# A change to a kernel

A Trainium2 kernel in Tile for eight cores. Each change is traced through the code before it is run; then its result is given, and at the end why.

## The inputs

From the reference program:

~~~python
kernel_name = 'mk_perceiver_d1_seqx_r4_1a2707'
~~~

The reference program's inputs, by name, type and shape, before any split over the cores:

~~~text
x: bfloat16 [4, 256, 256]
ctx_768: bfloat16 [4, 4096, 192]
L0_xattn_wq: bfloat16 [256, 256]
L0_xattn_bq: bfloat16 [256]
L0_xattn_wk: bfloat16 [256, 192]
L0_xattn_bk: bfloat16 [256]
L0_xattn_wv: bfloat16 [256, 192]
L0_xattn_bv: bfloat16 [256]
L0_xattn_wo: bfloat16 [256, 256]
L0_xattn_bo: bfloat16 [256]
L0_attn_w_qkv: bfloat16 [256, 768]
L0_attn_b_qkv: bfloat16 [768]
L0_attn_w_out: bfloat16 [256, 256]
L0_attn_b_out: bfloat16 [256]
L0_ffn_Wr: bfloat16 [256, 16]
L0_ffn_br: bfloat16 [16]
L0_ffn_W1: bfloat16 [16, 256, 1024]
L0_ffn_b1: bfloat16 [16, 1024]
L0_ffn_W2: bfloat16 [16, 1024, 256]
L0_ffn_b2: bfloat16 [16, 256]
~~~

## The kernel

This version passes the check below. Parts that the changes do not touch are left out, as marked.

~~~python
import numpy as np
import ml_dtypes
import concourse.bass as bass
import concourse.tile as tile
from concourse import mybir
BF = mybir.dt.bfloat16
F32 = mybir.dt.float32
AF = mybir.ActivationFunctionType
ALU = mybir.AluOpType
ALL = [list(range(8))]
EPS = 1e-5
SEL = 672
def input_shard_spec():
    b = ("core_a", "core_b")
    return {
        "x": (b, None, None),
        "ctx_768": (b, None, None),
        "L0_xattn_wq": ("hbm", None),
        "L0_xattn_bq": ("hbm",),
        "L0_xattn_wk": ("hbm", None),
        "L0_xattn_bk": ("hbm",),
# ... lines 22 to 32 stand in the diff
    c[:, 328:392] = np.abs(32 + q - key) <= 32
    return c
def _sels():
    out = np.zeros((2, 128, SEL), np.float32)
    for h in range(2):
        o = out[h]
        for s in range(160):
            half, d = (1 - h, s) if s < 32 else (h, s - 32)
            if s < 128:
                if d < 64:
                    o[half * 64 + d, s] = 1.0
                else:
                    o[half * 32 + d - 64, 128 + s] = 1.0
# ... lines 46 to 51 left out
        r = np.arange(64)
        o[r, 608 + (63 - r if h == 0 else r)] = 1.0
    return np.concatenate([out[0], out[1]], axis=1)
def kernel(tc, ins, outs):
    nc = tc.nc
    out = outs[0]
    v, act, pe, pool = nc.vector, nc.scalar, nc.tensor, nc.gpsimd
    bf = ml_dtypes.bfloat16
    cst_d = nc.inline_tensor(_consts().astype(bf), name="cst_d")
    sel_d = nc.inline_tensor(_sels().astype(bf), name="sel_d")
    g = lambda n: ins[n]
    from contextlib import ExitStack
    with ExitStack() as st:
        W = st.enter_context(tc.sbuf_pool(name="wp", bufs=1))
        S = st.enter_context(tc.sbuf_pool(name="sp", bufs=1))
        early = tc.sbuf_pool(name="early", bufs=1)
# ... lines 68 to 80 stand in the diff
        brow = W.tile([128, 128], BF, name="brow")
        b1n = W.tile([128, 128], BF, name="b1n")
        ctx_n = EP.tile([128, 32, 192], BF, name="ctx_n")
        ctx_v = g("ctx_768")[0].rearrange("(p k) d -> p k d", k=32)
        sel_all = EP.tile([128, 2 * SEL], BF, name="sel_all")
        wo_n = W.tile([128, 2, 256], BF, name="wo_n")
        wqkv = W.tile([128, 2, 768], BF, name="wqkv")
        wout = W.tile([128, 2, 256], BF, name="wout")
        wr_b = W.tile([128, 2, 16], BF, name="wr_b")
        bo_b = W.tile([128, 256], BF, name="bo_b")
        bout_b = W.tile([64, 256], BF, name="bout_b")
        br_b = W.tile([64, 16], BF, name="br_b")
        b2n = W.tile([128, 256], BF, name="b2n")
        W1a = W.tile([128, 12, 2, 1024], BF, name="W1a")
        W2a = W.tile([128, 12, 8, 256], BF, name="W2a")
        pool.memset(brow[:], 0.0)
        pool.memset(b2n[:], 0.0)
        eps_t = W.tile([128, 1], F32, name="eps_t")
        v.memset(eps_t[:], EPS)
        nc.sync.dma_start(out=x_t[:], in_=g("x")[0].rearrange("(h p) d -> p h d", p=128))
        act.dma_start(out=cst[:], in_=cst_d[:, :])
        nc.sync.dma_start(out=wq_n[:], in_=g("L0_xattn_wq")[:, :])
        act.dma_start(out=brow[0:1, :], in_=g("L0_xattn_bq")[:].rearrange("(r p) -> r p", p=128))
        act.dma_start(out=brow[1:2, :], in_=g("L0_xattn_bk")[:].rearrange("(r p) -> r p", p=128))
        act.dma_start(out=brow[2:4, :], in_=g("L0_xattn_bv")[:].rearrange("(r p) -> r p", p=128))
        act.dma_start(out=brow[4:10, :], in_=g("L0_attn_b_qkv")[:].rearrange("(r p) -> r p", p=128))
        nc.sync.dma_start(out=wk_n[:], in_=g("L0_xattn_wk")[:, :])
        nc.sync.dma_start(out=wv_n[:], in_=g("L0_xattn_wv")[:, :])
        for c in range(8):
            nc.sync.dma_start(out=ctx_n[:, 4 * c:4 * c + 4, :], in_=ctx_v[:, 4 * c:4 * c + 4, :])
        nc.sync.dma_start(out=sel_all[:], in_=sel_d[:, :])
        nc.sync.dma_start(out=wo_n[:], in_=g("L0_xattn_wo")[:, :].rearrange("(t p) d -> p t d", p=128))
        nc.sync.dma_start(out=wqkv[:], in_=g("L0_attn_w_qkv")[:, :].rearrange("(t p) d -> p t d", p=128))
        nc.sync.dma_start(out=wout[:], in_=g("L0_attn_w_out")[:, :].rearrange("(t p) d -> p t d", p=128))
        nc.sync.dma_start(out=wr_b[:], in_=g("L0_ffn_Wr")[:, :].rearrange("(t p) d -> p t d", p=128))
        nc.sync.dma_start(out=b1n[:], in_=g("L0_ffn_b1")[:, :].rearrange("e (m p) -> (e m) p", p=128))
        nc.sync.dma_start(out=b2n[0:16, :], in_=g("L0_ffn_b2")[:, :])
        nc.sync.dma_start(out=bo_b[:], in_=g("L0_xattn_bo")[:].unsqueeze(0).to_broadcast([128, 256]))
        nc.sync.dma_start(out=bout_b[:], in_=g("L0_attn_b_out")[:].unsqueeze(0).to_broadcast([64, 256]))
        nc.sync.dma_start(out=br_b[:], in_=g("L0_ffn_br")[:].unsqueeze(0).to_broadcast([64, 16]))
        W1s = [W1a[:, e] for e in range(12)]
        W2s = [W2a[:, e] for e in range(12)]
        def load_expert(e):
            nc.sync.dma_start(out=W1s[e], in_=g("L0_ffn_W1")[e].rearrange("(k p) h -> p k h", p=128))
            nc.sync.dma_start(out=W2s[e], in_=g("L0_ffn_W2")[e].rearrange("(m p) d -> p m d", p=128))
        for e in range(12):
            load_expert(e)
# ... lines 128 to 141 stand in the diff
            act.activation(out=r[:], in_=r[:], func=AF.Exp, scale=-0.5)
            return r
        def layernorm(src, n, dst, name):
            bs = S.tile([n, 6], F32, name=name + "_bs")
            mv = S.tile([n, 2], F32, name=name + "_mv")
            v.bn_stats(out=bs[:], in_=src)
            v.bn_aggr(out=mv[:], in_=bs[:])
            r = rstd_of(mv[:, 1:2].unsqueeze(1), n, 1, name + "_r")
            for d in (dst if isinstance(dst, (list, tuple)) else [dst]):
                v.tensor_scalar(out=d, in0=src, scalar1=mv[:, 0:1], scalar2=r[:, 0, :], op0=ALU.subtract, op1=ALU.mult)
        xh = EP.tile([128, 2, 256], BF, name="xh")
        bs1 = S.tile([128, 2, 6], F32, name="bs1")
        mv1 = S.tile([128, 2, 2], F32, name="mv1")
# ... lines 155 to 158 left out
        for h in range(2):
            v.tensor_scalar(out=xh[:, h, :], in0=x_t[:, h, :], scalar1=mv1[:, h, 0:1], scalar2=r1[:, h, :],
                            op0=ALU.subtract, op1=ALU.mult)
        bT_ps = misc([128, 128], BF)
        pe.transpose(out=bT_ps[:], in_=brow[:], identity=ident)
        bT = W.tile([128, 16], F32, name="bT")
        v.tensor_copy(out=bT[:], in_=bT_ps[:, 0:16])
        bTb = W.tile([128, 16], BF, name="bTb")
        v.tensor_copy(out=bTb[:], in_=bT_ps[:, 0:16])
        wq_ps = misc([128, 2, 128], BF)
        for k in range(2):
            pe.transpose(out=wq_ps[:, k, :], in_=wq_n[:, k * 128:(k + 1) * 128], identity=ident)
        wqT = EP.tile([128, 2, 128], BF, name="wqT")
        v.tensor_copy(out=wqT[:], in_=wq_ps[:])
        wkv_ps = misc([96, 4, 128], BF)
        for i, w in enumerate((wk_n, wv_n)):
            for k in range(2):
                pe.transpose(out=wkv_ps[:, 2 * i + k, :], in_=w[:, k * 96:(k + 1) * 96], identity=ident)
        wkvT = EP.tile([96, 4, 128], BF, name="wkvT")
        v.tensor_copy(out=wkvT[:], in_=wkv_ps[:])
        xT_ps = misc([128, 2, 256])
        first = True
        for k in range(2):
            for h in range(2):
                perm = flip if h == 0 else ident
                for base, d0, n in ((0, 0, 64), (128, 64, 32), (192, 96, 32)):
                    pe.matmul(xT_ps[:, k, base + h * n:base + h * n + n], lhsT=xh[:, h, k * 128:(k + 1) * 128],
                              rhs=perm[:, d0:d0 + n], start=True, stop=True)
        xT = EP.tile([128, 2, 256], BF, name="xT")
        v.tensor_copy(out=xT[:], in_=xT_ps[:])
# ... lines 189 to 200 stand in the diff
            t_ps = misc([96, 2, 4, 128], BF)
            for c in range(2):
                for kk in range(4):
                    pe.transpose(out=t_ps[:, c, kk, :], in_=ctx_n[:, gi * 4 + kk, c * 96:(c + 1) * 96], identity=ident)
            cT = EP.tile([96, 2, 512], BF, name="cT", bufs=2)
            v.tensor_copy(out=cT[:], in_=t_ps[:].rearrange("p c k n -> p c (k n)"))
            yield
            k_ps = misc([128, 512])
            for c in range(2):
                pe.matmul(k_ps[:], lhsT=wkvT[:, c, :], rhs=cT[:, c, :], start=(c == 0), stop=(c == 1))
            v.tensor_scalar(out=KT[:, gi * 512:(gi + 1) * 512], in0=k_ps[:], scalar1=bT[:, 1:2], scalar2=None, op0=ALU.add)
            yield
            v_ps = misc([128, 4, 128])
            for kk in range(4):
                for c in range(2):
                    pe.matmul(v_ps[:, kk, :], lhsT=cT[:, c, kk * 128:(kk + 1) * 128], rhs=wkvT[:, 2 + c, :],
                              start=(c == 0), stop=(c == 1))
# ... lines 218 to 261 stand in the diff
                p()
        def chain(*gens):
            for ge in gens:
                yield from ge
        for gi in range(2):
            for _ in proj(gi):
                pass
        def proj_rest():
            for gi in range(2, 8):
# ... lines 271 to 288 stand in the diff
                r = S.tile([128, 8, 1], F32, name="rA")
                v.reciprocal(out=r[:], in_=accX[:, :, 16:17])
                v.tensor_tensor(out=dst.rearrange("p (i d) -> p i d", d=16), in0=accX[:, :, 0:16],
# ... lines 292 to 345 stand in the diff
        q2T = W.tile([128, 2, 160], F32, name="q2T")
        k2T = W.tile([128, 2, 160], BF, name="k2T")
        def make_oT_E():
            op = misc([128, 2, 128])
            own = W.tile([128, 2, 256], BF, name="ownE")
            v.tensor_copy(out=own[:], in_=oE_all[:, bass.ds(bat, 2), :])
            for s in range(2):
                pe.matmul(op[:, s, :], lhsT=own[:, s, 0:128], rhs=sel[:, 0:128], start=True, stop=False)
                pe.matmul(op[:, s, :], lhsT=own[:, s, 128:256], rhs=sel[:, 128:256], start=False, stop=True)
            v.tensor_copy(out=oT[:, :, 0:128], in_=op[:])
        def make_oT_C():
            op = misc([128, 2, 32])
            own = W.tile([64, 2, 128], BF, name="ownC")
            v.tensor_copy(out=own[:], in_=oC_all[:, bass.ds(bat, 2), :])
            for s in range(2):
                pe.matmul(op[:, s, :], lhsT=own[:, s, :], rhs=sel[0:64, 256:288], start=True, stop=True)
            v.tensor_copy(out=oT[:, :, 128:160], in_=op[:])
        def make_x1(c0, n, name):
            p = misc([n, 256])
            pe.matmul(p[:], lhsT=sel[:, 288 + c0:288 + c0 + n], rhs=x_t[:, 0, :], start=True, stop=False)
            pe.matmul(p[:], lhsT=sel[:, 448 + c0:448 + c0 + n], rhs=x_t[:, 1, :], start=False, stop=False)
            for s in range(2):
                pe.matmul(p[:], lhsT=oT[:, s, c0:c0 + n], rhs=woT[:, s, :], start=False, stop=(s == 1))
            x1 = W.tile([n, 256], F32, name=name)
            v.tensor_tensor(out=x1[:], in0=p[:], in1=xb[0:n, :], op=ALU.add)
            return x1
        def transpose_x(src, n, dst):
            tp = misc([128, 2, n], BF)
            for k in range(2):
                pe.transpose(out=tp[:, k, :], in_=src[:, k * 128:(k + 1) * 128], identity=ident[0:n, 0:n])
            v.tensor_copy(out=dst, in_=tp[:])
        def qk(c0, n):
            for t in range(2):
                p = misc([128, 2, n])
                for w in range(2):
                    for k in range(2):
                        pe.matmul(p[:, w, :], lhsT=wqkv[:, k, w * 256 + t * 128:w * 256 + t * 128 + 128],
                                  rhs=x2T[:, k, c0:c0 + n], start=(k == 0), stop=(k == 1))
                v.tensor_scalar(out=q2T[:, t, c0:c0 + n], in0=p[:, 0, :], scalar1=bT[:, 4 + t:5 + t], scalar2=None, op0=ALU.add)
                v.tensor_scalar(out=k2T[:, t, c0:c0 + n], in0=p[:, 1, :], scalar1=bT[:, 6 + t:7 + t], scalar2=None, op0=ALU.add)
        def self_attn(blk, q0, k0, nk, mask, x1q):
            vp = misc([nk, 256])
            for k in range(2):
                pe.matmul(vp[:], lhsT=x2T[:, k, k0:k0 + nk], rhs=wqkv[:, k, 512:768], start=(k == 0), stop=(k == 1))
            v.tensor_copy(out=V2[0:nk, blk, :, 0:16], in_=vp[:].rearrange("p (i d) -> p i d", d=16))
            Q2 = W.tile([128, 2, 8, 64], BF, name="Q2")
            for t in range(2):
                v.tensor_tensor(out=Q2[:, t], in0=q2T[:, t, q0:q0 + 64].unsqueeze(1).to_broadcast([128, 8, 64]),
                                in1=bd.unsqueeze(2).to_broadcast([128, 8, 64]), op=ALU.mult)
            ps = PS.tile([nk, 2, 512], F32, name="ps")
            e = S.tile([nk, 16, 64], BF, name="e2")
            acc2 = misc([128, 8, 34])
            for t in range(2):
                pe.matmul(ps[:, t, :], lhsT=k2T[:, t, k0:k0 + nk], rhs=Q2[:, t].rearrange("p i q -> p (i q)"), start=True, stop=True)
                et = e[:, 8 * t:8 * t + 8, :]
                act.activation(out=et.rearrange("p i q -> p (i q)"), in_=ps[:, t, :], func=AF.Exp)
                v.tensor_tensor(out=et, in0=et, in1=mask[0:nk, :].unsqueeze(1).to_broadcast([nk, 8, 64]), op=ALU.mult)
            for j in range(8):
                pe.matmul(acc2[:, j, :], lhsT=e[:, 2 * j:2 * j + 2, :].rearrange("p i q -> p (i q)"),
                          rhs=V2[0:nk, blk, 2 * j:2 * j + 2, :].rearrange("p i d -> p (i d)"), start=(j == 0), stop=True,
                          skip_group_check=True)
            r = S.tile([128, 8, 2], F32, name="r2")
            v.reciprocal(out=r[:], in_=acc2[:].rearrange("p j (i d) -> p j i d", d=17)[:, :, :, 16])
            o2 = S.tile([64, 8, 2, 16], BF, name="o2")
            for i in range(2):
                v.tensor_tensor(out=o2[:, :, i, :], in0=acc2[64 * i:64 * i + 64, :, 17 * i:17 * i + 16],
                                in1=r[64 * i:64 * i + 64, :, i:i + 1].to_broadcast([64, 8, 16]), op=ALU.mult)
            o2T = S.tile([128, 2, 64], BF, name="o2T")
            transpose_x(o2[:].rearrange("p j i d -> p (j i d)"), 64, o2T[:])
            p = misc([64, 256])
            for s in range(2):
                pe.matmul(p[:], lhsT=o2T[:, s, :], rhs=wout[:, s, :], start=(s == 0), stop=(s == 1))
            x2 = W.tile([64, 256], F32, name="x2_%d" % blk)
            v.tensor_tensor(out=x2[:], in0=x1q, in1=ab[:], op=ALU.add)
            v.tensor_tensor(out=x2[:], in0=p[:], in1=x2[:], op=ALU.add)
            return x2
# ... lines 422 to 427 stand in the diff
            for k in range(2):
                pe.transpose(out=tp[:, k, :], in_=xf[:, k * 128:(k + 1) * 128], identity=orderf[:])
            x3f = S.tile([128, 2, 64], F32, name="x3Tf")
            v.tensor_copy(out=x3f[:], in_=tp[:])
            x3T = S.tile([128, 2, 64], BF, name="x3T")
            v.tensor_copy(out=x3T[:], in_=tp[:])
            lp = misc([64, 16])
            for k in range(2):
                pe.matmul(lp[:], lhsT=x3f[:, k, :], rhs=wr_f[:, k, :], start=(k == 0), stop=(k == 1))
            lg = S.tile([64, 16], F32, name="lg")
            v.tensor_tensor(out=lg[:], in0=lp[:], in1=br_b[:], op=ALU.add)
            mx = S.tile([64, 8], F32, name="mx")
            v.max(out=mx[:], in_=lg[:])
            nm = S.tile([64, 1], F32, name="nm")
            v.tensor_scalar(out=nm[:], in0=mx[:, 0:1], scalar1=-1.0, scalar2=None, op0=ALU.mult)
            ex = S.tile([64, 16], F32, name="ex")
            sm = S.tile([64, 1], F32, name="sm")
            act.activation(out=ex[:], in_=lg[:], func=AF.Exp, bias=nm[:], scale=1.0, accum_out=sm[:])
            rs = S.tile([64, 1], F32, name="rs")
            v.reciprocal(out=rs[:], in_=sm[:])
            gt = S.tile([64, 16], F32, name="gt")
            v.scalar_tensor_tensor(out=gt[:], in0=lg[:], scalar=mx[:, 1:2], in1=ex[:], op0=ALU.is_ge, op1=ALU.mult)
            gb = S.tile([64, 128], BF, name="gb")
            v.memset(gb[:], 0.0)
            v.tensor_scalar(out=gb[:, 0:16], in0=gt[:], scalar1=rs[:], scalar2=None, op0=ALU.mult)
            gp = misc([128, 64], BF)
            pe.transpose(out=gp[:], in_=gb[:], identity=ident[0:64, 0:64])
            gT = S.tile([128, 64], BF, name="gT")
            v.tensor_copy(out=gT[:], in_=gp[:])
# ... lines 457 to 478 stand in the diff
                                  start=(m == 0), stop=(m == 7))
                if blk == 0:
                    v.tensor_copy(out=C_T[:, :, e:e + 1], in_=yp[:, :, 64:65])
                Ge = G[:, e, :].unsqueeze(1).to_broadcast([128, 2, 64])
# ... lines 483 to 491 stand in the diff
                v.tensor_copy(out=cb[:, :, 0:16], in_=C_T[:])
                cp = misc([128, 2, 128], BF)
                for c in range(2):
                    pe.transpose(out=cp[:, c, :], in_=cb[:, c, :], identity=ident)
                v.tensor_tensor(out=C_n[:], in0=cp[:].rearrange("p c d -> p (c d)"), in1=b2n[:], op=ALU.add)
            yo = misc([64, 256])
            pe.matmul(yo[:], lhsT=gT[:], rhs=C_n[:], start=True, stop=False)
            pe.matmul(yo[:], lhsT=orderf[:], rhs=x2[:], start=False, stop=True)
            x2c = S.tile([64, 256], F32, name="x2c")
            v.tensor_copy(out=x2c[:], in_=yo[:])
            yt = misc([64, 256])
            for c in range(2):
                pe.transpose(out=yt[:, c * 128:(c + 1) * 128], in_=ysum[:, c, :], identity=identf[:])
# ... lines 505 to 528 stand in the diff
~~~

## The check

Each version is built for the chip and then run in the instruction-level simulator with its race detector on. The run must end, and the outputs must be finite and agree with the reference within bounds. A version can fail by a data race, a semaphore race, a deadlock, NaN or inf, wrong values, a read of memory that it has not written, or a refusal by the build. The simulator fills memory that was never written with NaN and refuses most reads of bytes that still belong to an earlier tile. Tile gives a tile its slot at its first write; tiles of one tag take their slots in the order in which the code first writes them, while other ready work may be reordered; a deadlock over slots is found when the kernel is built.

## Change 1, to the kernel above

~~~diff
--- before.py
+++ after.py
@@ -22,11 +22,12 @@
         "L0_xattn_wv": ("hbm", None),
     }
 def _consts():
-    c = np.zeros((128, 648), np.float32)
+    c = np.zeros((128, 396), np.float32)
     p = np.arange(128)
     c[p, p] = 1.0
     c[p, 128 + 127 - p] = 1.0
     c[p, 256 + p // 16] = 0.25
+    c[p, 392 + (p // 16) % 4] = 0.25
     q = np.arange(64)
     key = np.arange(128)[:, None]
     c[:, 264:328] = np.where(key < 32, q + key + 1, np.abs(q - (key - 32))) <= 32
@@ -68,13 +69,13 @@
         EP = early.__enter__()
         PS = st.enter_context(tc.psum_pool(name="ps", bufs=2))
         PA = st.enter_context(tc.psum_pool(name="pa", bufs=1))
-        PM = st.enter_context(tc.psum_pool(name="pm", bufs=3))
+        PM = st.enter_context(tc.psum_pool(name="pm", bufs=2))
         pid = nc.partition_id()
         par = pid % 2
         def misc(shape, dt=F32):
             return PM.tile(shape, dt, name="misc", tag="misc")
         x_t = W.tile([128, 2, 256], BF, name="x_t")
-        cst = W.tile([128, 648], BF, name="cst")
+        cst = W.tile([128, 396], BF, name="cst")
         wq_n = EP.tile([128, 256], BF, name="wq_n")
         wk_n = EP.tile([128, 192], BF, name="wk_n")
         wv_n = EP.tile([128, 192], BF, name="wv_n")
@@ -128,14 +129,13 @@
         ident = cst[:, 0:128]
         flip = cst[:, 128:256]
         bd = cst[:, 256:264]
+        bd4 = cst[:, 392:396]
         maskE = cst[:, 264:328]
         maskL = cst[:, 328:392]
         V_t = EP.tile([128, 32, 8, 17], BF, name="V_t")
         pool.memset(V_t[:], 1.0)
         V2 = W.tile([128, 2, 16, 17], BF, name="V2")
         pool.memset(V2[:], 1.0)
-        oE_m = W.tile([128, 256], BF, name="oE_m")
-        pool.memset(oE_m[:], 0.0)
         def rstd_of(var, n, w, name):
             r = S.tile([n, w, 1], F32, name=name)
             act.activation(out=r[:], in_=var, func=AF.Ln, bias=eps_t[0:n, :], scale=1.0)
@@ -189,12 +189,12 @@
         q_ps = misc([128, 256])
         for k in range(2):
             pe.matmul(q_ps[:], lhsT=wqT[:, k, :], rhs=xT[:, k, :], start=(k == 0), stop=(k == 1))
-        QA = EP.tile([128, 8, 128], BF, name="QA")
-        QB = EP.tile([128, 8, 64], BF, name="QB")
+        QA = EP.tile([128, 4, 128], BF, name="QA")
+        QB = EP.tile([128, 4, 64], BF, name="QB")
         QC = EP.tile([128, 8, 64], BF, name="QC")
-        for Q, o, n in ((QA, 0, 128), (QB, 128, 64), (QC, 192, 64)):
-            v.scalar_tensor_tensor(out=Q[:], in0=q_ps[:, o:o + n].unsqueeze(1).to_broadcast([128, 8, n]),
-                                   scalar=bT[:, 0:1], in1=bd.unsqueeze(2).to_broadcast([128, 8, n]),
+        for Q, o, n, m, w in ((QA, 0, 128, bd4, 4), (QB, 128, 64, bd4, 4), (QC, 192, 64, bd, 8)):
+            v.scalar_tensor_tensor(out=Q[:], in0=q_ps[:, o:o + n].unsqueeze(1).to_broadcast([128, w, n]),
+                                   scalar=bT[:, 0:1], in1=m.unsqueeze(2).to_broadcast([128, w, n]),
                                    op0=ALU.add, op1=ALU.mult)
         KT = EP.tile([128, 4096], BF, name="KT")
         def proj(gi):
@@ -218,44 +218,63 @@
             v.tensor_copy(out=V_t[:, gi * 4:gi * 4 + 4, :, 0:16].rearrange("p k i d -> p (k i) d"),
                           in_=v_ps[:].rearrange("p k (i d) -> p (k i) d", d=16))
             yield
-        acc = PA.tile([128, 512], F32, name="acc")
-        accA = acc[:, 0:136].rearrange("p (i d) -> p i d", d=17)
-        accB = acc[:, 136:272].rearrange("p (j d) -> p j d", d=34)
-        accC = acc[:, 272:408].rearrange("p (j d) -> p j d", d=34)
-        started = [False]
+        accs = [PA.tile([128, 512], F32, name="acc%d" % i) for i in range(2)]
+        accA = [a[:, 0:136].rearrange("p (i d) -> p i d", d=17) for a in accs]
+        accB = [a[:, 136:272].rearrange("p (j d) -> p j d", d=34) for a in accs]
+        accC = accs[0][:, 272:408].rearrange("p (j d) -> p j d", d=34)
+        started = [False, False]
+        def av64(accX, cols, rhs, last):
+            for kh in range(2):
+                r = slice(64 * kh, 64 * kh + 64)
+                pe.matmul(accX[kh], lhsT=cols[r], rhs=rhs[r], start=not started[kh], stop=last, skip_group_check=True)
+                started[kh] = True
         def unit_A(kt):
             ps = PS.tile([128, 2, 512], F32, name="ps")
-            for b in range(2):
-                pe.matmul(ps[:, b, :], lhsT=KT[:, kt * 128:(kt + 1) * 128],
-                          rhs=QA[:, 4 * b:4 * b + 4, :].rearrange("p i q -> p (i q)"), start=True, stop=True)
+            for rr in range(2):
+                r = slice(64 * rr, 64 * rr + 64)
+                pe.matmul(ps[:, rr, :], lhsT=KT[r, kt * 128:(kt + 1) * 128],
+                          rhs=QA[r].rearrange("p i q -> p (i q)"), start=True, stop=True)
             eS = EP.tile([128, 8, 128], BF, name="eS", bufs=5)
             act.activation(out=eS[:].rearrange("p i q -> p (i q)"), in_=ps[:].rearrange("p b n -> p (b n)"), func=AF.Exp)
             def av():
                 for i in range(8):
-                    pe.matmul(accA[:, i, :], lhsT=eS[:, i, :], rhs=V_t[:, kt, i, :], start=not started[0],
-                              stop=(kt == 31), skip_group_check=True)
-                    started[0] = True
+                    av64([a[:, i, :] for a in accA], eS[:, i, :], V_t[:, kt, i, :], kt == 31)
             return av
-        def unit_BC(kt, Q, accX):
+        def unit_B(kt):
+            ps = PS.tile([128, 2, 512], F32, name="ps")
+            for b in range(2):
+                for rr in range(2):
+                    r = slice(64 * rr, 64 * rr + 64)
+                    pe.matmul(ps[:, rr, 256 * b:256 * b + 256], lhsT=KT[r, (kt + b) * 128:(kt + b + 1) * 128],
+                              rhs=QB[r].rearrange("p i q -> p (i q)"), start=True, stop=True)
+            eS = EP.tile([128, 2, 2, 2, 128], BF, name="eS", bufs=5)
+            act.activation(out=eS[:].rearrange("p r b j q -> p (r b j q)"), in_=ps[:].rearrange("p b n -> p (b n)"), func=AF.Exp)
+            def av():
+                for b in range(2):
+                    for j in range(4):
+                        av64([a[:, j, :] for a in accB], eS[:, j // 2, b, j % 2, :],
+                             V_t[:, kt + b, 2 * j:2 * j + 2, :].rearrange("p i d -> p (i d)"), kt + b == 31)
+            return av
+        def unit_C(kt):
             ps = PS.tile([128, 2, 512], F32, name="ps")
             for b in range(2):
                 pe.matmul(ps[:, b, :], lhsT=KT[:, (kt + b) * 128:(kt + b + 1) * 128],
-                          rhs=Q[:].rearrange("p i q -> p (i q)"), start=True, stop=True)
+                          rhs=QC[:].rearrange("p i q -> p (i q)"), start=True, stop=True)
             eS = EP.tile([128, 2, 4, 128], BF, name="eS", bufs=5)
             act.activation(out=eS[:].rearrange("p b j q -> p (b j q)"), in_=ps[:].rearrange("p b n -> p (b n)"), func=AF.Exp)
             def av():
                 for b in range(2):
                     for j in range(4):
-                        pe.matmul(accX[:, j, :], lhsT=eS[:, b, j, :],
+                        pe.matmul(accC[:, j, :], lhsT=eS[:, b, j, :],
                                   rhs=V_t[:, kt + b, 2 * j:2 * j + 2, :].rearrange("p i d -> p (i d)"),
-                                  start=not started[0], stop=(kt + b == 31), skip_group_check=True)
-                        started[0] = True
+                                  start=(kt + b + j == 0), stop=(kt + b == 31), skip_group_check=True)
             return av
-        def run(units, side, lag=2):
+        def run(units, side, lag=2, per=1):
             pend = []
             for u in units:
                 pend.append(u())
-                next(side, None)
+                for _ in range(per):
+                    next(side, None)
                 if len(pend) > lag:
                     pend.pop(0)()
             for p in pend:
@@ -271,18 +290,10 @@
                 for _ in proj(gi):
                     yield
                     yield
-        units = []
-        for kt in range(0, 32, 2):
-            units += [lambda kt=kt: unit_A(kt), lambda kt=kt: unit_A(kt + 1), lambda kt=kt: unit_BC(kt, QB, accB)]
-        run(units, proj_rest())
-        sel = W.tile([128, SEL], BF, name="sel")
-        v.tensor_copy(out=sel[:], in_=sel_all[:, bass.ds(par * SEL, SEL)])
-        orderf = W.tile([64, 64], F32, name="orderf")
-        v.tensor_copy(out=orderf[:], in_=sel[0:64, 608:672])
-        def gather(mine, every, rows):
+        def gather(mine, every):
             with tc.collective(replica_groups=ALL, shared_outs=[every], sems=1) as cc:
                 (recv,) = cc.sems
-                inc = cc.remote_dma_broadcast_einops(every, mine, remote_sem=recv, repeat="R p f -> S p R f")
+                cc.remote_dma_broadcast_einops(every, mine, remote_sem=recv, repeat="R p f -> S p R f")
                 cc.wait_inc(recv, 16, acquire=[every])
         def normalize(accX, n, dst):
             if n == 128:
@@ -292,54 +303,58 @@
                                 in1=r[:].to_broadcast([128, 8, 16]), op=ALU.mult)
             else:
                 r = S.tile([128, 4, 2], F32, name="rB")
-                v.reciprocal(out=r[:], in_=accX[:].rearrange("p j (i d) -> p j i d", d=17)[:, :, :, 16])
+                v.reciprocal(out=r[:], in_=accX.rearrange("p j (i d) -> p j i d", d=17)[:, :, :, 16])
                 dd = dst.rearrange("p (j i d) -> p j i d", i=2, d=16)
                 for i in range(2):
                     v.tensor_tensor(out=dd[:, :, i, :], in0=accX[64 * i:64 * i + 64, :, 17 * i:17 * i + 16],
                                     in1=r[64 * i:64 * i + 64, :, i:i + 1].to_broadcast([64, 4, 16]), op=ALU.mult)
-        oE_all = W.tile([128, 8, 256], BF, name="oE_all", tag="every", bufs=2)
-        normalize(accA, 128, oE_m[:, 0:128])
-        normalize(accB, 64, oE_m[0:64, 128:256])
-        gather(oE_m[:], oE_all[:], 128)
-        run([lambda kt=kt: unit_BC(kt, QC, accC) for kt in range(0, 32, 2)], iter(()))
-        oC_m = W.tile([64, 128], BF, name="oC_m")
-        oC_all = W.tile([64, 8, 128], BF, name="oC_all")
-        normalize(accC, 64, oC_m[:])
-        gather(oC_m[:], oC_all[:], 64)
-        early.__exit__(None, None, None)
-        LP = st.enter_context(tc.sbuf_pool(name="late", bufs=2, reuse_waits="tile"))
-        W1b = LP.tile([128, 4, 2, 1024], BF, name="W1b", bufs=1)
-        W2b = LP.tile([128, 4, 8, 256], BF, name="W2b", bufs=1)
-        W1s += [W1b[:, e] for e in range(4)]
-        W2s += [W2b[:, e] for e in range(4)]
-        for e in range(12, 16):
-            load_expert(e)
+        sel = W.tile([128, SEL], BF, name="sel")
+        orderf = W.tile([64, 64], F32, name="orderf")
         woT = W.tile([128, 2, 256], BF, name="woT")
-        wo_ps = misc([128, 2, 256], BF)
-        for t in range(2):
-            for o in range(2):
-                pe.transpose(out=wo_ps[:, t, o * 128:(o + 1) * 128], in_=wo_n[:, o, t * 128:(t + 1) * 128], identity=ident)
-        v.tensor_copy(out=woT[:], in_=wo_ps[:])
-        b1T_ps = misc([128, 128], BF)
-        pe.transpose(out=b1T_ps[:], in_=b1n[:], identity=ident)
         b1T = W.tile([128, 16, 8], BF, name="b1T")
         nb1 = W.tile([128, 16, 8], BF, name="nb1")
-        v.tensor_copy(out=b1T[:].rearrange("p e m -> p (e m)"), in_=b1T_ps[:])
-        v.tensor_scalar(out=nb1[:].rearrange("p e m -> p (e m)"), in0=b1T_ps[:], scalar1=-1.0, scalar2=None, op0=ALU.mult)
         wr_f = W.tile([128, 2, 16], F32, name="wr_f")
-        v.tensor_copy(out=wr_f[:], in_=wr_b[:])
         identf = W.tile([128, 128], F32, name="identf")
-        v.tensor_copy(out=identf[:], in_=ident)
-        xb_ps = misc([128, 256])
-        for t in range(2):
-            pe.matmul(xb_ps[:], lhsT=bTb[:, 2 + t:3 + t].to_broadcast([128, 128]), rhs=woT[:, t, :], start=(t == 0), stop=(t == 1))
         xb = W.tile([128, 256], F32, name="xb")
-        v.tensor_tensor(out=xb[:], in0=xb_ps[:], in1=bo_b[:], op=ALU.add)
-        ab_ps = misc([64, 256])
-        for t in range(2):
-            pe.matmul(ab_ps[:], lhsT=bTb[:, 8 + t:9 + t].to_broadcast([128, 64]), rhs=wout[:, t, :], start=(t == 0), stop=(t == 1))
         ab = W.tile([64, 256], F32, name="ab")
-        v.tensor_tensor(out=ab[:], in0=ab_ps[:], in1=bout_b[:], op=ALU.add)
+        def later_weights():
+            v.tensor_copy(out=sel[:], in_=sel_all[:, bass.ds(par * SEL, SEL)])
+            v.tensor_copy(out=orderf[:], in_=sel[0:64, 608:672])
+            v.tensor_copy(out=wr_f[:], in_=wr_b[:])
+            v.tensor_copy(out=identf[:], in_=ident)
+            yield
+            wo_ps = misc([128, 2, 256], BF)
+            for t in range(2):
+                for o in range(2):
+                    pe.transpose(out=wo_ps[:, t, o * 128:(o + 1) * 128], in_=wo_n[:, o, t * 128:(t + 1) * 128], identity=ident)
+            v.tensor_copy(out=woT[:], in_=wo_ps[:])
+            b1T_ps = misc([128, 128], BF)
+            pe.transpose(out=b1T_ps[:], in_=b1n[:], identity=ident)
+            v.tensor_copy(out=b1T[:].rearrange("p e m -> p (e m)"), in_=b1T_ps[:])
+            v.tensor_scalar(out=nb1[:].rearrange("p e m -> p (e m)"), in0=b1T_ps[:], scalar1=-1.0, scalar2=None, op0=ALU.mult)
+            yield
+            xb_ps = misc([128, 256])
+            for t in range(2):
+                pe.matmul(xb_ps[:], lhsT=bTb[:, 2 + t:3 + t].to_broadcast([128, 128]), rhs=woT[:, t, :], start=(t == 0), stop=(t == 1))
+            v.tensor_tensor(out=xb[:], in0=xb_ps[:], in1=bo_b[:], op=ALU.add)
+            ab_ps = misc([64, 256])
+            for t in range(2):
+                pe.matmul(ab_ps[:], lhsT=bTb[:, 8 + t:9 + t].to_broadcast([128, 64]), rhs=wout[:, t, :], start=(t == 0), stop=(t == 1))
+            v.tensor_tensor(out=ab[:], in0=ab_ps[:], in1=bout_b[:], op=ALU.add)
+            yield
+        units = []
+        for kt in range(0, 32, 2):
+            units += [lambda kt=kt: unit_A(kt), lambda kt=kt: unit_A(kt + 1), lambda kt=kt: unit_B(kt)]
+        run(units, chain(proj_rest(), later_weights()))
+        oE_m = W.tile([128, 256], BF, name="oE_m")
+        oE_all = W.tile([128, 8, 256], BF, name="oE_all", tag="every", bufs=2)
+        pool.memset(oE_m[:], 0.0)
+        accS = S.tile([128, 272], F32, name="accS")
+        v.tensor_copy(out=accS[:], in_=accs[1][:, 0:272])
+        v.tensor_tensor(out=accS[:], in0=accs[0][:, 0:272], in1=accS[:], op=ALU.add)
+        normalize(accS[:, 0:136].rearrange("p (i d) -> p i d", d=17), 128, oE_m[:, 0:128])
+        normalize(accS[:, 136:272].rearrange("p (j d) -> p j d", d=34), 64, oE_m[0:64, 128:256])
+        gather(oE_m[:], oE_all[:])
         bat = (pid // 2) * 2
         oT = W.tile([128, 2, 160], BF, name="oT")
         x2T = W.tile([128, 2, 160], BF, name="x2T")
@@ -422,6 +437,7 @@
         C_T = W.tile([128, 2, 16], F32, name="C_T")
         C_n = W.tile([128, 256], BF, name="C_n")
         def moe(blk, x2):
+            SU = S
             xf = S.tile([64, 256], F32, name="x3f")
             layernorm(x2[:], 64, xf[:], "ln3")
             tp = misc([128, 2, 64])
@@ -457,22 +473,24 @@
             gps = PS.tile([128, 16, 64], F32, name="gps", tag="ps")
             for e in range(16):
                 pe.matmul(gps[:, e, :], lhsT=ident[:, e:e + 1].to_broadcast([128, 128]), rhs=gT[:], start=(e % 8 == 0), stop=True, skip_group_check=True)
-            G = LP.tile([128, 16, 64], F32, name="G")
+            G = S.tile([128, 16, 64], BF, name="G", bufs=2)
             v.tensor_copy(out=G[:], in_=gps[:])
-            ysum = S.tile([128, 2, 64], F32, name="ysum")
-            for e in range(16):
-                hp = misc([128, 8, 64])
+            yield
+            ysum = S.tile([128, 2, 64], F32, name="ysum", bufs=2)
+            n = 65 if blk == 0 else 64
+            def w1(e):
+                hp = misc([128, 8, 64]) if blk == 0 else PS.tile([128, 8, 64], F32, name="hp", tag="ps")
                 for m in range(8):
                     for k in range(2):
                         pe.matmul(hp[:, m, :], lhsT=W1s[e][:, k, m * 128:(m + 1) * 128], rhs=x3T[:, k, :],
                                   start=(k == 0), stop=(k == 1))
-                u = LP.tile([128, 8, 66], BF, name="u")
+                u = SU.tile([128, 8, 66], BF, name="u", tag="u%d" % blk, bufs=2)
                 v.tensor_tensor(out=u[:, :, 0:64], in0=hp[:], in1=nb1[:, e, :].unsqueeze(2).to_broadcast([128, 8, 64]), op=ALU.max)
-                n = 64
                 if blk == 0:
-                    n = 65
-                    v.tensor_copy(out=u[:, :, 64:65], in_=b1T[:, e, :].unsqueeze(2))
-                yp = misc([128, 2, 66])
+                    pool.tensor_copy(out=u[:, :, 64:65], in_=b1T[:, e, :].unsqueeze(2))
+                return u
+            def w2(e, u):
+                yp = PA.tile([128, 2, 66], F32, name="yp", tag="acc1")
                 for c in range(2):
                     for m in range(8):
                         pe.matmul(yp[:, c, 0:n], lhsT=W2s[e][:, m, c * 128:(c + 1) * 128], rhs=u[:, m, 0:n],
@@ -483,9 +501,17 @@
                 if e == 0:
                     v.tensor_tensor(out=ysum[:], in0=yp[:, :, 0:64], in1=Ge, op=ALU.mult)
                 else:
-                    yg = S.tile([128, 2, 64], F32, name="yg")
+                    yg = S.tile([128, 2, 64], F32, name="yg", bufs=2)
                     v.tensor_tensor(out=yg[:], in0=yp[:, :, 0:64], in1=Ge, op=ALU.mult)
                     pool.tensor_tensor(out=ysum[:], in0=ysum[:], in1=yg[:], op=ALU.add)
+            prev = None
+            for e in range(17):
+                cur = w1(e) if e < 16 else None
+                yield
+                if prev is not None:
+                    w2(e - 1, prev)
+                    yield
+                prev = cur
             if blk == 0:
                 cb = S.tile([128, 2, 128], BF, name="cb")
                 v.memset(cb[:], 0.0)
@@ -505,24 +531,58 @@
             res = W.tile([64, 256], BF, name="res%d" % blk)
             v.tensor_tensor(out=res[:], in0=yt[:], in1=x2c[:], op=ALU.add)
             every = W.tile([64, 8, 256], BF, name="every%d" % blk, tag="every", bufs=2)
-            gather(res[:], every[:], 64)
+            gather(res[:], every[:])
             ev = every[:].rearrange("p (b h) f -> p h b f", h=2)
             nc.sync.dma_start(out=out[:, 64 - 64 * blk:128 - 64 * blk, :].rearrange("b p f -> p b f"), in_=ev[:, 0])
-            act.dma_start(out=out[:, 128 + 64 * blk:192 + 64 * blk, :].rearrange("b p f -> p b f"), in_=ev[:, 1])
-        make_oT_E()
-        x1E = make_x1(0, 128, "x1E")
-        xh2 = W.tile([128, 256], BF, name="xh2E")
-        layernorm(x1E[:], 128, xh2[:], "ln2E")
-        transpose_x(xh2, 128, x2T[:, :, 0:128])
-        x1Eq = make_x1(32, 64, "x1Eq")
-        qk(0, 128)
-        x2E = self_attn(0, 32, 0, 128, maskE, x1Eq[:])
-        moe(0, x2E)
-        make_oT_C()
-        x1L = make_x1(96, 64, "x1L")
-        xh2L = W.tile([64, 256], BF, name="xh2L")
-        layernorm(x1L[:], 64, xh2L[:], "ln2L")
-        transpose_x(xh2L, 64, x2T[:, :, 96:160])
-        qk(96, 64)
-        x2L = self_attn(1, 96, 64, 96, maskL, x1L[:])
-        moe(1, x2L)
+            nc.sync.dma_start(out=out[:, 128 + 64 * blk:192 + 64 * blk, :].rearrange("b p f -> p b f"), in_=ev[:, 1])
+        def chain_E():
+            make_oT_E()
+            yield
+            x1E = make_x1(0, 128, "x1E")
+            xh2 = W.tile([128, 256], BF, name="xh2E")
+            layernorm(x1E[:], 128, xh2[:], "ln2E")
+            yield
+            transpose_x(xh2, 128, x2T[:, :, 0:128])
+            x1Eq = make_x1(32, 64, "x1Eq")
+            yield
+            qk(0, 128)
+            yield
+            x2E = self_attn(0, 32, 0, 128, maskE, x1Eq[:])
+            yield
+            yield from moe(0, x2E)
+        def chain_L():
+            make_oT_C()
+            yield
+            x1L = make_x1(96, 64, "x1L")
+            xh2L = W.tile([64, 256], BF, name="xh2L")
+            layernorm(x1L[:], 64, xh2L[:], "ln2L")
+            yield
+            transpose_x(xh2L, 64, x2T[:, :, 96:160])
+            yield
+            qk(96, 64)
+            yield
+            x2L = self_attn(1, 96, 64, 96, maskL, x1L[:])
+            yield
+            yield from moe(1, x2L)
+        E = chain_E()
+        run([lambda kt=kt: unit_C(kt) for kt in range(0, 32, 2)], E)
+        oC_m = W.tile([64, 128], BF, name="oC_m")
+        oC_all = W.tile([64, 8, 128], BF, name="oC_all")
+        normalize(accC, 64, oC_m[:])
+        gather(oC_m[:], oC_all[:])
+        early.__exit__(None, None, None)
+        LP = st.enter_context(tc.sbuf_pool(name="late", bufs=2, reuse_waits="tile"))
+        W1b = LP.tile([128, 4, 2, 1024], BF, name="W1b", bufs=1)
+        W2b = LP.tile([128, 4, 8, 256], BF, name="W2b", bufs=1)
+        W1s += [W1b[:, e] for e in range(4)]
+        W2s += [W2b[:, e] for e in range(4)]
+        for e in range(12, 16):
+            load_expert(e)
+        L = chain_L()
+        live = [L, E]
+        while live:
+            for ge in list(live):
+                try:
+                    next(ge)
+                except StopIteration:
+                    live.remove(ge)
~~~

### Trace

1. The diff, in order.
 - `_consts`/`cst`: 648 columns become 396, with `bd4` at 392:396.
 - PSUM pools: `pm` goes from 3 to 2 bufs. `acc` becomes `acc0` and `acc1`.
 - `oE_m` and its memset move later.
 - `QA`/`QB` are 4 heads wide. `unit_A` and `unit_B` use 64-row halves, `av64` splits the sum over two banks, and `unit_C` keeps K=128.
 - `run` gains `per`. `gather` loses `rows`.
 - `later_weights` becomes a generator beside the A/B units. `accS` joins the halves.
 - `moe` becomes a generator with `w1`/`w2`. `G`, `ysum`, `yg` and `u` get two bufs, `yp` takes tag `acc1`, and block 1's `hp` takes tag `ps`.
 - `chain_E` runs beside the C units, then interleaves with `chain_L`.

2. Constants. Masks occupy 264:328 and 328:392, and `bd4` 392:396, so 396 columns hold all of it. `(p // 16) % 4` picks the head within a 64-row half, matching `KT[r]` with `QA[r]`.

3. PSUM banks. `ps` is 4 KiB times 2 bufs, 4 banks. `acc0` and `acc1` take 2, and `misc` times 2 takes 2. That is exactly 8.

4. Do two row tiles ever write one bank? In `unit_A`, rows 0-63 write `ps[:, 0, :]` and rows 64-127 write `ps[:, 1, :]`, one bank each. `unit_B` writes `ps[:, rr, 256*b:...]`, again bank rr. `av64` sends kh=0 to `acc0` and kh=1 to `acc1`. The Trainium skill's page on PSUM warns only of different row tiles in the same bank, so the separate banks close this.

5. Accumulate bits. The first `av64` call is head 0 of `unit_A(0)`, with `start=True` in each bank; every later call has False and meets clear or own bits. `unit_C` starts at kt+b+j==0 and clears `acc0`'s bits, not its data. The A and B sums are complete by then, so `accS` still reads them. C columns 272:408 find clear bits and overwrite.

6. Head order in B: `eS[:, j // 2, b, j % 2, :]` for j=3 is half 1, pair 1, heads 6 and 7. V uses `2 * j:2 * j + 2`, also 6 and 7. They agree.

7. `accS`: the copy reads `accs[1]`, then the add takes one PSUM input and one SBUF input, which is legal on VectorE. `normalize` reads `accS` and `r` both from partition 64, the same quadrant. `pool.tensor_copy` of `b1T` into `u` is SBUF to SBUF, legal on GpSimd. Column 65 of `u` is never read, because n=65.

8. Side generators. `proj_rest` yields 6·3·2 = 36 times, and `later_weights` runs on calls 37 to 39 of 48, so `sel`, `woT`, `xb` and `ab` are written before `chain_E`.

9. Progress of E. Calls 1 to 5 are oT, x1, transpose, qk and self-attention; call 6 is the `moe` prefix to its first yield; call 7 is `w1(0)`, call 8 `w1(1)`, call 9 `w2(0)`. For e≥1, `w1(e)` is call 6+2e. The 16 C units make 16 calls, ending at `w1(5)`. `W1s` holds 12 experts then, and experts 12-15 are appended before the live loop. No index runs out.

10. The live loop runs `live = [L, E]`. L's call 6, the `moe(1)` prefix, comes in round 6. E has then made 16+5 = 21 calls, the last being `w2(6)`. So the code order is: `moe(1)` prefix, then E's call 22 = `w1(8)` of block 0, and later `w1(9)` to `w1(15)`.

11. Which tiles does block 0 still need at that moment? `w1(8..15)` reads `x3T` as `rhs=x3T[:, k, :]`. The final `pe.matmul(yo[:], lhsT=gT[:], ...)` reads `gT`. Both are `S.tile(...)` with no `bufs`, and `S` is made with `bufs=1`. The diff doubles `G`, `ysum`, `yg` and `u`, but not these. Block 1 allocates `x3T` and `gT` under the same names, hence the same tags.

12. Could that be only a stall, with block 0's work moving ahead? Follow the `misc` slots, first written in code order: block 1's `tp`, `lp`, `gp`, then block 0's `hp` for e=8.
 - `tp` is read by `v.tensor_copy(out=x3f[:], in_=tp[:])` and by `v.tensor_copy(out=x3T[:], in_=tp[:])`. The first can go, because block 0's `x3Tf` was finished by its `lp`. The second needs the sole `x3T` slot, which block 0 frees only after `w1(15)`. So `tp` keeps one `misc` slot.
 - `lp` takes the other slot and frees it at the `lg` add.
 - `gp` takes it next. Its reader `v.tensor_copy(out=gT[:], in_=gp[:])` needs the sole `gT` slot, held by block 0 until its `yo` matmul. So `gp` keeps the second slot.

13. Block 0's `hp` is `misc([128, 8, 64]) if blk == 0`. At e=8 it needs a `misc` slot and both are held. `tp` waits for `x3T`, `x3T` waits for block 0's `w1(15)`, and that waits for `hp(8)`. `gp` waits for `gT`, and `gT` waits for `yo`, later still. The cycle closes. Reordering other ready work does not help, since `hp(8)` must come after `tp` and `gp` within the tag, and neither can be freed.

14. Could `hp(8)` be ahead of `tp` in the tag? The round count in step 10 puts it after: L goes first in each round, and the six L calls have no yield inside the prefix. Even an offset of a round or two leaves experts below 15 outstanding.

15. Remaining places, briefly. `yp` on `acc1` is first written after `accS` has read it. The `every` tag has two slots in the order `oE_all`, `every0`, `every1`, and `oE_all` is done after `make_oT_E`. SBUF grows by about 10 KiB in `S`, offset by smaller `QA`, `QB`, `cst` and the removal of `LP`'s `G` and `u`; no total near the limit appears.

16. Weighing: the row tiling, bits and indices close. The slot cycle through `misc`, `x3T` and `gT` is fixed by code order, so it is met on every schedule while the kernel is built, before any value is computed. The forecast is a deadlock over slots.

Verdict before the run: it deadlocks (chance of passing: 6 in 100).

### Result

The version deadlocked.

~~~text
concourse.bass_interp.DeadlockException: Deadlock detected!
Tile x3T_2328 (needed by I-2329, InstTensorCopy from kernel.py::449) is waiting for a slot of tag 'x3T' (without tag= or offset=, a tile's tag is its name) of pool 'sp' (bufs=1); all of that tag's slots are held by x3T_1706.
Tile misc_2372 (needed by I-2373, InstMatmult from kernel.py::485) is waiting for a slot of tag 'misc' (without tag= or offset=, a tile's tag is its name) of pool 'pm' (bufs=2); all of that tag's slots are held by misc_2323, misc_2349.
Tile gT_2351 (needed by I-2352, InstTensorCopy from kernel.py::472) is waiting for a slot of tag 'gT' (without tag= or offset=, a tile's tag is its name) of pool 'sp' (bufs=1); all of that tag's slots are held by gT_1729.
If the tiles on a line above must be live at the same time, raise bufs= for their tag or give some of them another tag.
Core 0, ins I-2354, InstMatmult from kernel.py::475 deadlocked waiting for instruction I-2352, InstTensorCopy from kernel.py::472 to complete in instruction I-2354
Core 0, ins I-2355, InstMatmult from kernel.py::475 deadlocked waiting for instruction I-2352, InstTensorCopy from kernel.py::472 to complete in instruction I-2355
Core 0, ins I-2355, InstMatmult from kernel.py::475 deadlocked waiting for instruction I-2354, InstMatmult from kernel.py::475 to start in instruction I-2355
Core 0, ins I-2356, InstMatmult from kernel.py::475 deadlocked waiting for instruction I-2354, InstMatmult from kernel.py::475 to start in instruction I-2356
Core 0, ins I-2357, InstMatmult from kernel.py::475 deadlocked waiting for instruction I-2356, InstMatmu
~~~

## Trying a fix

Steps 11 to 13 found this fault. The message's x3T_2328 waits on x3T_1706, gT_2351 on gT_1729, and misc_2372 on misc_2323 and misc_2349, which are block 1's tp and gp. The repair must give x3T and gT a second slot; the ring then opens at its source.

~~~diff
--- before.py
+++ after.py
@@ -446,5 +446,5 @@
             x3f = S.tile([128, 2, 64], F32, name="x3Tf")
             v.tensor_copy(out=x3f[:], in_=tp[:])
-            x3T = S.tile([128, 2, 64], BF, name="x3T")
+            x3T = S.tile([128, 2, 64], BF, name="x3T", bufs=2)
             v.tensor_copy(out=x3T[:], in_=tp[:])
             lp = misc([64, 16])
@@ -469,5 +469,5 @@
             gp = misc([128, 64], BF)
             pe.transpose(out=gp[:], in_=gb[:], identity=ident[0:64, 0:64])
-            gT = S.tile([128, 64], BF, name="gT")
+            gT = S.tile([128, 64], BF, name="gT", bufs=2)
             v.tensor_copy(out=gT[:], in_=gp[:])
             gps = PS.tile([128, 16, 64], F32, name="gps", tag="ps")
~~~

Both blocks can now hold their own x3T and gT, so the copies out of tp and gp run and free both misc slots before hp(8). G and ysum already have two slots, u has a tag per block, and the other tiles of the moe prefix die before its first yield. The cost is 384 more bytes per partition. A race or a wrong value that the build error hid remains the main risk. Chance of passing: 82 in 100.

The patched version was refused by the build.

~~~text
ValueError: Not enough space for pool "early" with 52.375 kb per partition, max_allocated=0 in MemoryType.SB. There was 52.3125 kb per partition left
Pool allocated at kernel.py:69
~~~

### A second try, on top of the first

The first try fell short in space. This build stops at the pool "early", so the run neither confirms nor refutes the slot cure. "early" needs 52.375 kb per partition and 52.3125 kb are left, 0.0625 kb or 64 bytes too few. The second x3T costs 2 * 64 * 2 = 256 bytes and the second gT 64 * 2 = 128, so 384 bytes went; without them about 320 bytes were spare, and step 15 missed how near the limit was. Both copies are needed, so at least 64 bytes must come from elsewhere. The change's accS holds 272 * 4 = 1088 bytes in S and is dead after the two normalize calls. x2c, 256 * 4 = 1024 bytes, is first written at the end of a block. Under accS's tag it costs nothing and delays no other tile.

~~~diff
--- before.py
+++ after.py
@@ -524,5 +524,5 @@
             pe.matmul(yo[:], lhsT=gT[:], rhs=C_n[:], start=True, stop=False)
             pe.matmul(yo[:], lhsT=orderf[:], rhs=x2[:], start=False, stop=True)
-            x2c = S.tile([64, 256], F32, name="x2c")
+            x2c = S.tile([64, 256], F32, name="x2c", tag="accS")
             v.tensor_copy(out=x2c[:], in_=yo[:])
             yt = misc([64, 256])
~~~

The shared slot stays at 1088 bytes and frees 1024, against 64 missing, so "early" should fit. Its order is accS, block 0's x2c, block 1's x2c, and each is finished before the next is written, so no new cycle arises. The late pool needs 32 KiB for W1b and W2b, within the space of "early". The double x3T and gT should end the slot cycle; an unseen race or wrong value is the remaining risk. Chance of passing: 82 in 100.

The patched version passed the check.

The pass shows that `x3T` and `gT` with `bufs=2` end the slot cycle, and that `x2c` under tag `accS` makes room for them. It cures both faults and keeps the overlap of `chain_L` with `chain_E`. It gives up only a slot of its own for `x2c`, which must wait until `accS` is read. The `x2c` line was not tested alone, and the patched version was not run on a chip.

## Why change 1 failed

A tile named once in a pool with `bufs=1`, and given no `bufs=` of its own, serves one block at a time, and a tag's slots go out in the order of first writes in the code. The build's report of slots held and awaited shows that rule at work. Before the change `moe(0, x2E)` was issued whole before `moe(1, x2L)`, and `misc` had three slots.

The second fault is one of space: every pool that is open together has to fit in a partition, so a second slot can be refused for its bytes. A tag with one slot, shared by tiles whose lives do not overlap, costs only its largest tile.

On a chip. The build stops while the instructions are being ordered, so no program exists and nothing reaches a chip.

The trace in hindsight. The forecast was right. Steps 10 to 13 decided it: the round count that puts block 1's prefix before `w1(8)`, then `tp` and `gp` pinning both `misc` slots. Recounted, the call numbers (16 C units, call 21 as `w2(6)`, call 22 as `w1(8)`), the eight PSUM banks and the roughly 10 KiB growth of `S` (10432 bytes) hold.

Three details are false, and the forecast rests on none of them. In step 11 the diff does not double `G`, which came from `LP`, a pool made with `bufs=2`, and still has two slots in `S`. In step 4 the page on PSUM does not warn "only" of row tiles: it also warns of two engines in one bank.

Step 15 counts the removal of `LP`'s `G` and `u` as an offset, but `LP` opens only after `early` has closed. With them it came to about 42 KiB, less than `early`, so removing them gives nothing back while `early` is open. Its "no total near the limit appears" rested on no formed total. The first try's refusal shows how near it was: 384 more bytes overran by 64, so the changed kernel had about 320 bytes per partition to spare. The patched version keeps the lines behind steps 4 to 6, and its pass bears out their values.

To carry over. When two generator chains that call the same helper are interleaved, list every tile of the helper whose tag has too few slots for both chains, and check whether the first chain still needs it when the second reaches its first write, following any PSUM tile left unread into its own tag. Such a wait is only a stall unless the first chain in turn needs something that the waiting chain holds or has yet to do, such as an earlier first write in a tag that both use. Before adding a slot, form the total of the partition's bytes.
